# A change to a kernel

A Trainium2 kernel in Tile. Each change is traced through the code before it is run; then its result is given, and at the end why.

## The inputs

The reference program's inputs, by name, type and shape:

~~~text
L0_attn_a_x: float32 [4, 1024, 256]
L0_attn_a_kernel: float32 [3, 16, 256, 64]
L0_attn_a_WO: float32 [1, 1024, 256]
L0_attn_b_w_down_q: float32 [128, 256]
L0_attn_b_w_down_kv: float32 [128, 256]
L0_attn_b_w_up_q: float32 [1024, 128]
L0_attn_b_w_up_k: float32 [1024, 128]
L0_attn_b_w_up_v: float32 [1024, 128]
L0_attn_b_w_out: float32 [256, 1024]
L0_attn_b_ln_scale: float32 [256]
L0_attn_b_ln_bias: float32 [256]
L0_ffn_w1: float32 [256, 1024]
L0_ffn_b1: float32 [1024]
L0_ffn_w2: float32 [1024, 256]
L0_ffn_b2: float32 [256]
~~~

## The kernel

This version passes the check below.

~~~python
from contextlib import ExitStack
import concourse.bass as bass
import concourse.tile as tile
from concourse import mybir
from concourse.bass import ts
from concourse.masks import make_identity
from concourse._compat import with_exitstack
F32 = mybir.dt.float32
AF = mybir.ActivationFunctionType
ALU = mybir.AluOpType
AX = mybir.AxisListType
PSUM = bass.MemoryType.PSUM
P = 128
B, S, D = 4, 1024, 256
H, DH = 16, 64
F = 1024
NC = D // P
NT = S // P
NF = F // P
QB = 512
NQB = S // QB
TQ = QB // P
SQ = 32
NG = P // SQ
HB = 2
NHB = NT // HB
LAG = 4
NK = 2 * NT + 1
SENT = NG * HB * NK * SQ
POOL_DMA = 5
EPS = 1e-5
@with_exitstack
def hybrid_block_kernel(
    ctx: ExitStack,
    tc: tile.TileContext,
    x, wqkv_a, wo_a, wdq, wdkv, wuq, wuk, wuv, wo_b, ln_s, ln_b, w1, b1, w2, b2,
    rope_cos, rope_sin, out,
):
    nc = tc.nc
    ctx.enter_context(tc.manual_schedule())
    const = ctx.enter_context(tc.tile_pool(name="const", bufs=1))
    small = ctx.enter_context(tc.tile_pool(name="small", bufs=6))
    ps_sc = ctx.enter_context(tc.tile_pool(name="ps_sc", bufs=3, space=PSUM))
    ps_mm = ctx.enter_context(tc.tile_pool(name="ps_mm", bufs=2, space=PSUM))
    pool = lambda name, bufs: ctx.enter_context(tc.tile_pool(name=name, bufs=bufs))
    pp, tp, ptp, otp, tmp = pool("p", 2), pool("T", 2), pool("pT", 2), pool("oT", 1), pool("tmp", 1)
    lowp, highp, xnp, rp = pool("low", 2), pool("high", 2), pool("xn", 1), pool("rope", 2)
    qkp, vp, wp, wop = pool("qk", 2), pool("v", 2), pool("wp", 2), pool("wo", 2)
    xv = x.rearrange("(b t p) d -> b p t d", p=P, t=NT)
    ov = out.rearrange("(b t p) d -> b p t d", p=P, t=NT)
    xs = [const.tile([P, NT, D], F32, tag=f"x{b}", name=f"x{b}") for b in range(B)]
    for h in range(NQB):
        nc.sync.dma_start(xs[0][:, ts(h, TQ), :], xv[0, :, ts(h, TQ), :])
    ident = const.tile([P, P], F32, name="ident")
    make_identity(nc, ident)
    eps = const.tile([P, 1], F32, name="eps")
    nc.vector.memset(eps, EPS)
    b1_sb = const.tile([P, NF], F32, name="b1_sb")
    lns_sb = const.tile([P, NC], F32, name="lns_sb")
    lnb_sb = const.tile([P, NC], F32, name="lnb_sb")
    w1_sb = const.tile([P, NC, F], F32, name="w1_sb")
    w2_sb = const.tile([P, NF, D], F32, name="w2_sb")
    b2_sb = const.tile([P, D], F32, name="b2_sb")
    wd_sb = const.tile([P, 2, NC, P], F32, name="wd_sb")
    cos_sb = const.tile([P, S], F32, name="cos_sb")
    sin_sb = const.tile([P, S], F32, name="sin_sb")
    def load_rest():
        for b in range(1, B):
            nc.sync.dma_start(xs[b], xv[b])
        nc.gpsimd.dma_start(w1_sb, w1.rearrange("(c p) f -> p c f", p=P))
        nc.gpsimd.dma_start(w2_sb, w2.rearrange("(c p) d -> p c d", p=P))
        nc.gpsimd.dma_start(b2_sb, b2.partition_broadcast(P))
        for i, w in enumerate((wdq, wdkv)):
            nc.gpsimd.dma_start(wd_sb[:, i], w.rearrange("(c p) r -> p c r", p=P))
        for j in range(2):
            nc.gpsimd.dma_start(cos_sb[j * DH : (j + 1) * DH, :], rope_cos)
            nc.gpsimd.dma_start(sin_sb[j * DH : (j + 1) * DH, :], rope_sin)
        nc.gpsimd.dma_start(b1_sb, b1.rearrange("(c p) -> p c", p=P))
        nc.gpsimd.dma_start(lns_sb, ln_s.rearrange("(c p) -> p c", p=P))
        nc.gpsimd.dma_start(lnb_sb, ln_b.rearrange("(c p) -> p c", p=P))
    def scaling(name, blocks, again=False):
        where = {}
        for b, qb in blocks:
            for t in range(TQ):
                where[b, qb * TQ + t] = len(where)
        m = len(where)
        mv = const.tile([P, m, 2], F32, name=f"{name}_mv")
        rstd = const.tile([P, m], F32, name=f"{name}_rstd")
        shift = const.tile([P, m], F32, name=f"{name}_shift")
        more = const.tile([P, m], F32, name=f"{name}_more") if again else None
        def measure(b, t):
            stats = small.tile([P, 6], F32, tag="stats", name="stats")
            nc.vector.bn_stats(stats, xs[b][:, t, :])
            nc.vector.bn_aggr(mv[:, where[b, t], :], stats)
        def finish():
            nc.scalar.activation(rstd, mv[:, :, 1], AF.Sqrt, bias=eps)
            nc.vector.reciprocal(rstd, rstd)
            if again:
                nc.vector.tensor_mul(more, mv[:, :, 1], rstd)
                nc.vector.tensor_mul(more, more, rstd)
                nc.scalar.activation(more, more, AF.Sqrt, bias=eps)
                nc.vector.reciprocal(more, more)
            nc.vector.tensor_mul(shift, mv[:, :, 0], rstd)
            nc.vector.tensor_scalar_mul(shift, shift, -1.0)
        def get(b, t):
            i = slice(where[b, t], where[b, t] + 1)
            return shift[:, i], rstd[:, i], more[:, i] if again else None
        return measure, finish, {k: (lambda k=k: get(*k)) for k in where}
    def standardize(dst, src, shift, rstd):
        nc.scalar.activation(dst, src, AF.Identity, scale=rstd, bias=shift)
    def transposed(dst, src, c, affine=None):
        tr = ps_mm.tile([P, TQ, P], F32, tag="mm", name="tr")
        for t in range(TQ):
            nc.tensor.transpose(tr[:, t, :], src[:, t, ts(c, P)], ident)
        trf = tr.rearrange("p t q -> p (t q)")
        if affine is None:
            nc.scalar.copy(dst[:, c, :], trf)
        else:
            nc.scalar.activation(
                dst[:, c, :], trf, AF.Identity,
                scale=affine[0][:, c : c + 1], bias=affine[1][:, c : c + 1],
            )
    def paired(out, parts, first=True, last=True):
        for i, (lhsT, rhs) in enumerate(parts):
            for j in range(2):
                nc.tensor.matmul(
                    out[ts(j, DH)], lhsT[:, ts(j, DH)], rhs[j],
                    start=(first and i == 0), stop=(last and i == len(parts) - 1),
                )
    def attention(prep_batch, prep_pair, wo):
        pairs = [(b, pr) for b in range(B) for pr in range(NF)]
        steps = [(g, qs) for g in range(len(pairs)) for qs in range(NT)]
        n = len(steps)
        pieces, first = {}, []
        tiles, wos = {}, {}
        def load_out(g):
            wos[g] = wop.tile([P, D], F32, tag="wo", name="wo")
            nc.gpsimd.dma_start(wos[g], wo[ts(pairs[g][1], P), :])
        for g, (b, pr) in enumerate(pairs):
            for k, f in prep_batch(b) if pr == 0 else ():
                first.append(f) if g == 0 else pieces.setdefault(NT * g - 4 * NT + k, []).append(f)
            tiles[g], load, work = prep_pair(b, pr)
            if g < 2:
                first.insert(g, load)
            else:
                pieces.setdefault(NT * g - NT - 4, []).append(load)
            pieces.setdefault(NT * g - 1, []).append(lambda g=g: load_out(g))
            for k, f in work:
                first.append(f) if g == 0 else pieces.setdefault(NT * g - NT + k, []).append(f)
        av = {}
        sc, probs, total, T, pT, oT = {}, {}, {}, {}, {}, {}
        def scores(s):
            g, qs = steps[s]
            qT, kT = tiles[g]["qT"], tiles[g]["kT"]
            for j in range(2):
                sc[s, j] = ps_sc.tile([P, S], F32, tag="sc", name="sc")
            for m in range(S // 512):
                for j in range(2):
                    rows = slice(j * DH, (j + 1) * DH)
                    nc.tensor.matmul(
                        sc[s, j][:, ts(m, 512)], qT()[rows, ts(qs, P)], kT()[rows, ts(m, 512)],
                        start=True, stop=True,
                    )
        def exponentials(s, j):
            if j == 0:
                probs[s] = pp.tile([P, NK, NG, SQ], F32, tag="p", name="p")
                total[s] = small.tile([P, 2], F32, tag="total", name="total")
            nmax = small.tile([P, 1], F32, tag="nmax", name="nmax")
            nc.vector.tensor_reduce(nmax, sc[s, j], AX.X, ALU.max, negate=True)
            nc.scalar.activation(
                probs[s][:, ts(j, NT)].rearrange("p k c i -> p (k c i)"), sc.pop((s, j)), AF.Exp,
                bias=nmax, accum_out=total[s][:, j : j + 1],
            )
        def invert(s):
            t = total.pop(s)
            nc.vector.reciprocal(t, t)
            nc.scalar.copy(
                probs[s][:, 2 * NT].rearrange("p (j c) i -> p j (c i)", j=2),
                t.unsqueeze(2).to_broadcast([P, 2, DH]),
            )
        def turn(s):
            h, q = divmod(s, HB)
            if q == 0:
                T[h] = tp.tile([P, SENT], F32, tag="T", name="T").rearrange(
                    "p (c q k i) -> p c q k i", c=NG, q=HB, k=NK
                )
            nc.vector.transpose(
                T[h][:, :, q, :, :].rearrange("p c k i -> p k c i"), probs.pop(s)
            )
        squares = [(a, c) for a in range(NG) for c in range(NG)]
        def send(h, engine, which):
            if h not in pT:
                pT[h] = ptp.tile([P, SENT], F32, tag="pT", name="pT").rearrange(
                    "p (a q k i) -> p a q k i", a=NG, q=HB, k=NK
                )
            for a, c in which:
                engine.dma_start(pT[h][ts(c, SQ), a], T[h][ts(a, SQ), c])
        def weigh(h, part):
            v = tiles[HB * h // NT]["v"]()
            if part == 0:
                av[h] = ps_mm.tile([P, HB * P], F32, tag="mm", name="av")
            half = range(part * NT // 2, (part + 1) * NT // 2)
            paired(
                av[h], [(v[:, k], [pT[h][:, :, :, j * NT + k, :] for j in range(2)]) for k in half],
                first=(part == 0), last=(part == 1),
            )
            if part == 1:
                got = tmp.tile([P, HB * P], F32, tag="sums", name="sums")
                nc.scalar.copy(got, av.pop(h))
                oT[h] = otp.tile([P, HB * P], F32, tag="oT", name="oT")
                nc.gpsimd.tensor_tensor(
                    oT[h].rearrange("p (q a i) -> p a q i", a=NG, i=SQ),
                    got.rearrange("p (a q i) -> p a q i", a=NG, i=SQ),
                    pT.pop(h)[:, :, :, 2 * NT, :],
                    op=ALU.mult,
                )
        def project(h):
            g, t0 = divmod(HB * h, NT)
            b, pr = pairs[g]
            po = ps_mm.tile([P, HB, D], F32, tag="mm", name="po")
            for t in range(HB):
                paired(po[:, t, :], [(oT[h][:, ts(t, P)], [wos[g]] * 2)])
            oT.pop(h)
            got = tmp.tile([P, HB, D], F32, tag="tmp", name="got")
            nc.scalar.copy(got, po)
            xd = xs[b][:, t0 : t0 + HB, :]
            nc.gpsimd.tensor_add(xd, xd, got)
        def steps_with(others):
            for k, f in others:
                pieces.setdefault(k, []).append(f)
            for s in range(-1, n + LAG + 1):
                h, part = divmod(s - LAG, HB)
                ahead = 0 <= s + 1 < n
                if 0 <= s < n:
                    invert(s)
                if ahead:
                    scores(s + 1)
                    exponentials(s + 1, 0)
                if part == 0 and 0 <= s // HB - 1 < n // HB:
                    send(s // HB - 1, nc.gpsimd, squares[len(squares) - POOL_DMA :])
                    T.pop(s // HB - 1)
                if part == 0 and 0 <= h - 1 < n // HB:
                    project(h - 1)
                if 0 <= h < n // HB:
                    weigh(h, part)
                if ahead:
                    exponentials(s + 1, 1)
                if 0 <= s < n:
                    turn(s)
                if part == 1 and 0 <= s < n:
                    send(s // HB, nc.sync, squares[: len(squares) - POOL_DMA])
                for f in pieces.get(s, ()):
                    f()
        return first, steps_with
    blocks = [(b, qb) for b in range(B) for qb in range(NQB)]
    class Rows:
        def __init__(self, name, sets, again=False):
            self.finish, self.get, self.by = [], {}, {}
            for i, which in enumerate(sets):
                measure, finish, get = scaling(f"{name}{i}", which, again)
                self.finish.append(finish)
                self.get.update(get)
                self.by.update({k: measure for k in get})
        def measure(self, n, t):
            b, t = blocks[n][0], blocks[n][1] * TQ + t
            self.by[b, t](b, t)
        def factors(self, n, t):
            return self.get[blocks[n][0], blocks[n][1] * TQ + t]()
    def ffn(rows, store):
        xn, hT, gT, po = {}, {}, {}, {}
        def normed(n):
            b, qb = blocks[n]
            xn[n] = xnp.tile([P, TQ, D], F32, tag="xn", name="xn")
            for t in range(TQ):
                xt = xs[b][:, qb * TQ + t, :]
                standardize(xn[n][:, t, :], xt, *rows.factors(n, t)[:2])
                nc.gpsimd.tensor_add(xt, xt, b2_sb)
        def turned(n):
            hT[n] = lowp.tile([P, NC, QB], F32, tag="low", name="hT")
            for c in range(NC):
                transposed(hT[n], xn[n], c)
        def up(n, f):
            if f == 0:
                gT[n] = tp.tile([P, SENT], F32, tag="T", name="gT")[
                    :, : NF * QB
                ].rearrange("p (f q) -> p f q", f=NF)
            ph = ps_sc.tile([P, QB], F32, tag="sc", name="ph")
            for c in range(NC):
                nc.tensor.matmul(
                    ph, w1_sb[:, c, ts(f, P)], hT[n][:, c, :],
                    start=(c == 0), stop=(c == NC - 1),
                )
            nc.scalar.activation(gT[n][:, f, :], ph, AF.Gelu, bias=b1_sb[:, f : f + 1])
        def down(n, t):
            b, qb = blocks[n]
            if t % 2 == 0:
                po[n] = ps_mm.tile([P, 2, D], F32, tag="mm", name="po")
            for f in range(NF):
                nc.tensor.matmul(
                    po[n][:, t % 2, :], gT[n][:, f, ts(t, P)], w2_sb[:, f, :],
                    start=(f == 0), stop=(f == NF - 1),
                )
            if t % 2:
                t0 = qb * TQ + t - 1
                xd = xs[b][:, t0 : t0 + 2, :]
                nc.vector.tensor_add(xd, xd, po[n])
                if store:
                    nc.sync.dma_start(ov[b, :, t0 : t0 + 2, :], xd)
        return normed, turned, up, down
    def ffn_between(rows, store, n_steps, nxt=None, prologue=(), ramp=None):
        normed, turned, up, down = ffn(rows, store)
        prologue = list(prologue)
        n = n_steps
        ends = [(n - 20 + i, lambda i=i: rows.measure(i // TQ, i % TQ)) for i in range(2 * TQ)]
        ends += [(n - 2, lambda: rows.finish[0]()), (n - 2, lambda: normed(0)), (n - 1, lambda: turned(0))]
        ends += [(n - 1 + (0, 0, 0, 1, 2, 2, 3, 3)[f], lambda f=f: up(0, f)) for f in range(NF)]
        ends += [(n, lambda: normed(1))]
        ends += [(n + 1, lambda m=m, t=t: rows.measure(m, t)) for m in range(2, 6) for t in range(TQ)]
        ends += [(n + 2, lambda: rows.finish[1]()), (n + 3, lambda: turned(1)), (n + 4, lambda: down(0, 0))]
        def rest():
            for t in range(1, TQ):
                down(0, t)
            for m in range(1, len(blocks)):
                for f in range(NF):
                    up(m, f)
                    if f == 1 and m + 1 < len(blocks):
                        normed(m + 1)
                    if f == 2 and m == 1:
                        for i in range(2 * TQ):
                            rows.measure(6 + i // TQ, i % TQ)
                    if f == 3 and nxt:
                        for t in range(TQ):
                            nxt.measure(m - 1, t) if m <= 6 else None
                    if f == 4 and m == 3:
                        rows.finish[2]()
                        if nxt:
                            nxt.finish[0]()
                    for _ in range((0, 0, 0, 0, 1, 1, 2, 2)[m]):
                        if prologue:
                            prologue.pop(0)()
                if m + 1 < len(blocks):
                    turned(m + 1)
                    for t in range(TQ):
                        down(m, t)
            while prologue:
                prologue.pop(0)()
            if nxt:
                nxt.finish[1]()
            else:
                for t in range(TQ):
                    down(len(blocks) - 1, t)
        last = [(t - 1, lambda t=t: down(len(blocks) - 1, t)) for t in range(TQ)]
        if nxt:
            last += [
                (12 + 2 * i, lambda i=i: nxt.measure(6 + i // TQ, i % TQ)) for i in range(2 * TQ)
            ] + [(30, lambda: nxt.finish[2]())]
        return ends, rest, last
    def layer_a():
        scale_a = 1.0 / (DH * DH * H)
        hTs = {}
        rows = Rows("a", (blocks[:1], blocks[1:2], blocks[2:]))
        def batch_a(b):
            work = []
            for qb in range(NQB):
                k = {}
                def straight(t, b=b, k=k, qb=qb):
                    if t == 0 and b == 0:
                        for i in range(TQ):
                            rows.measure(qb, i)
                        rows.finish[qb]()
                    if t == 0:
                        k["xn"] = xnp.tile([P, TQ, D], F32, tag="xn", name="xn")
                    standardize(
                        k["xn"][:, t, :], xs[b][:, qb * TQ + t, :],
                        *rows.factors(NQB * b + qb, t)[:2],
                    )
                def turned(c, b=b, k=k, qb=qb):
                    if c == 0:
                        p, tag = ((lowp, "low"), (highp, "high"))[qb]
                        hTs[b, qb] = p.tile([P, NC, QB], F32, tag=tag, name="hT")
                    transposed(hTs[b, qb], k["xn"], c)
                work += [(10 * qb + t, lambda t=t, f=straight: f(t)) for t in range(TQ)]
                work += [(10 * qb + 5 + 2 * c, lambda c=c, f=turned: f(c)) for c in range(NC)]
            return work
        def pair_a(b, pr):
            made = {}
            def load():
                w = made["w"] = wp.tile([P, 3, NC, P], F32, tag="w", name="w")
                for i in (1, 0, 2):
                    nc.gpsimd.dma_start(
                        w[:, i], wqkv_a[i, :, ts(pr, P)].rearrange("(c p) f -> p c f", p=P)
                    )
            def qk(i, qb):
                name = ("qT", "kT")[i]
                if qb == 0:
                    made[name] = qkp.tile([P, S], F32, tag=name, name=name)
                pq = ps_mm.tile([P, QB], F32, tag="mm", name="pq")
                paired(pq, [
                    (made["w"][:, i, c, :], [hTs[b, qb][:, c, :]] * 2) for c in range(NC)
                ])
                dst = made[name][:, ts(qb, QB)]
                if i == 0:
                    nc.scalar.mul(dst, pq, scale_a)
                else:
                    nc.scalar.copy(dst, pq)
            def values(m):
                if m == 0:
                    made["v"] = vp.tile([P, NT, P], F32, tag="v", name="v")
                pv = ps_mm.tile([P, 2, P], F32, tag="mm", name="pv")
                for t in range(2):
                    qb, tt = divmod(2 * m + t, TQ)
                    paired(pv[:, t, :], [
                        (hTs[b, qb][:, c, ts(tt, P)], [made["w"][:, 2, c, :]] * 2)
                        for c in range(NC)
                    ])
                nc.scalar.copy(made["v"][:, ts(m, 2), :], pv)
            work = [(5 - 4 * i + 2 * qb, lambda i=i, qb=qb: qk(i, qb)) for i in (1, 0) for qb in range(NQB)]
            work += [(5 + 2 * m, lambda m=m: values(m)) for m in range(NT // 2)]
            return {name: lambda name=name: made[name] for name in ("qT", "kT", "v")}, load, work
        later = [(4 + i, lambda i=i: rows.measure(2 + i // TQ, i % TQ)) for i in range(6 * TQ)]
        later += [(4 + 6 * TQ, lambda: rows.finish[2]())]
        first, steps = attention(batch_a, pair_a, wo_a)
        return first, lambda others: steps(later + others)
    def layer_b(rows):
        scale_b = 1.0 / 8.0
        cs = {}
        def batch_b(b):
            work = []
            for qb in range(NQB):
                k = {}
                def first(t, b=b, k=k, qb=qb):
                    if t == 0:
                        if b:
                            k["x1"] = xnp.tile([P, TQ, D], F32, tag="xn", name="x1")
                        else:
                            k["x1"] = ptp.tile([P, SENT], F32, tag="pT", name="x1")[
                                :, : TQ * D
                            ].rearrange("p (t d) -> p t d", t=TQ)
                    xt = xs[b][:, qb * TQ + t, :]
                    standardize(k["x1"][:, t, :], xt, *rows.factors(NQB * b + qb, t)[:2])
                    nc.gpsimd.tensor_add(xt, xt, k["x1"][:, t, :])
                def second(t, b=b, k=k, qb=qb):
                    x1 = k["x1"][:, t, :]
                    nc.scalar.mul(x1, x1, rows.factors(NQB * b + qb, t)[2])
                def turned(c, k=k):
                    if c == 0:
                        k["hT"] = lowp.tile([P, NC, QB], F32, tag="low", name="hT")
                    transposed(k["hT"], k["x1"], c, affine=(lns_sb, lnb_sb))
                def down(i, k=k, qb=qb):
                    if qb == 0:
                        cs[b, i] = highp.tile([P, NC, QB], F32, tag="high", name=f"c{i}").rearrange(
                            "p c q -> p (c q)"
                        )
                    pc = ps_mm.tile([P, QB], F32, tag="mm", name="pc")
                    paired(pc, [(wd_sb[:, i, c, :], [k["hT"][:, c, :]] * 2) for c in range(NC)])
                    nc.scalar.copy(cs[b, i][:, ts(qb, QB)], pc)
                work += [(10 * qb + t, lambda t=t, f=first: f(t)) for t in range(TQ)]
                work += [(10 * qb + t + 2, lambda t=t, f=second: f(t)) for t in range(TQ)]
                work += [(10 * qb + 7 + 2 * c, lambda c=c, f=turned: f(c)) for c in range(NC)]
                work += [(3 * NT + 1 - 2 * i, lambda i=i, f=down: f(i)) for i in range(2)]
            return work
        def pair_b(b, pr):
            made = {}
            def load():
                w = made["w"] = wp.tile([P, 3, NC, P], F32, tag="w", name="w")[:, :, 0, :]
                for i, up in enumerate((wuq, wuk, wuv)):
                    nc.gpsimd.dma_start(w[:, i], up[:, ts(pr, P)])
            def qk(i, qb):
                pq = ps_mm.tile([P, QB], F32, tag="mm", name="pq")
                paired(pq, [(made["w"][:, i, :], [cs[b, i][:, ts(qb, QB)]] * 2)])
                straight = rp.tile([P, QB], F32, tag="straight", name="straight")
                made[i, qb] = straight
                nc.scalar.mul(straight, pq, (scale_b, 1.0)[i])
            def rotate(i, qb):
                name, cols = ("qT", "kT")[i], ts(qb, QB)
                if qb == 0:
                    made[name] = qkp.tile([P, S], F32, tag=name, name=name)
                straight, dst = made[i, qb], made[name][:, cols]
                nc.gpsimd.tensor_mul(dst, straight, cos_sb[:, cols])
                nc.gpsimd.tensor_mul(straight, straight, sin_sb[:, cols])
                for r in range(2):
                    nc.gpsimd.dma_start(dst[r::2], straight[1 - r :: 2], accum_op=ALU.add)
            def values(qb):
                if qb == 0:
                    made["v"] = vp.tile([P, NT, P], F32, tag="v", name="v")
                pv = ps_mm.tile([P, TQ, P], F32, tag="mm", name="pv")
                for t in range(TQ):
                    lhsT = cs[b, 1][:, ts(qb * TQ + t, P)]
                    paired(pv[:, t, :], [(lhsT, [made["w"][:, 2, :]] * 2)])
                nc.scalar.copy(made["v"][:, ts(qb, TQ), :], pv)
            work = []
            for i in (1, 0):
                for qb in range(NQB):
                    k = 3 - 4 * i + 2 * qb
                    work += [(k, lambda i=i, qb=qb: qk(i, qb))]
                    work += [(k + 1, lambda i=i, qb=qb: rotate(i, qb))]
            work += [(5 + 2 * qb, lambda qb=qb: values(qb)) for qb in range(NQB)]
            return {name: lambda name=name: made[name] for name in ("qT", "kT", "v")}, load, work
        return attention(batch_b, pair_b, wo_b)
    n_steps = B * NF * NT
    sets = (blocks[:2], blocks[2:6], blocks[6:])
    first_a, steps_a = layer_a()
    rows_b = Rows("b", sets, again=True)
    first_b, steps_b = layer_b(rows_b)
    end_a, rest_a, ramp_b = ffn_between(Rows("f", sets), False, n_steps, rows_b, first_b)
    end_b, rest_b, _ = ffn_between(Rows("g", sets), True, n_steps)
    for f in first_a[:2]:
        f()
    load_rest()
    for f in first_a[2:]:
        f()
    steps_a(end_a)
    rest_a()
    steps_b(ramp_b + end_b)
    rest_b()
def _rope_tables():
    import numpy as np
    base = 10000.0
    inv_freq = 1.0 / base ** (np.arange(0, DH, 2, dtype=np.float32) / DH)
    freqs = np.outer(np.arange(S, dtype=np.float32), inv_freq)
    cos = np.concatenate([np.cos(freqs), np.cos(freqs)], -1)[:, ::2]
    sin = np.concatenate([np.sin(freqs), np.sin(freqs)], -1)[:, ::2]
    cos = np.repeat(cos.T, 2, axis=0)
    sin = np.repeat(sin.T, 2, axis=0)
    sin[1::2] *= -1.0
    return cos.astype(np.float32), sin.astype(np.float32)
def kernel(**inputs):
    import numpy as np
    import concourse.bacc as bacc
    from concourse.bass_utils import run_bass_kernel_spmd
    given = {k: np.asarray(v) for k, v in inputs.items()}
    a, b, f = "L0_attn_a_", "L0_attn_b_", "L0_ffn_"
    cos, sin = _rope_tables()
    laid = {
        "x": given[a + "x"].reshape(B * S, D),
        "wqkv_a": given[a + "kernel"].transpose(0, 2, 1, 3).reshape(3, D, F),
        "wo_a": given[a + "WO"][0].reshape(DH, H, D).transpose(1, 0, 2).reshape(F, D),
        "wdq": given[b + "w_down_q"].T,
        "wdkv": given[b + "w_down_kv"].T,
        "wuq": given[b + "w_up_q"].T,
        "wuk": given[b + "w_up_k"].T,
        "wuv": given[b + "w_up_v"].T,
        "wo_b": given[b + "w_out"].T,
        "ln_s": given[b + "ln_scale"],
        "ln_b": given[b + "ln_bias"],
        "w1": given[f + "w1"],
        "b1": given[f + "b1"],
        "w2": given[f + "w2"],
        "b2": given[f + "b2"],
        "rope_cos": cos,
        "rope_sin": sin,
    }
    nc = bacc.Bacc("TRN2", target_bir_lowering=False, num_devices=1)
    arrays, args = {}, []
    for name, v in laid.items():
        arrays[f"in_{name}"] = v = np.ascontiguousarray(v)
        args.append(
            nc.dram_tensor(f"in_{name}", v.shape, mybir.dt.from_np(v.dtype), kind="ExternalInput").ap()
        )
    args.append(nc.dram_tensor("out_0", (B * S, D), F32, kind="ExternalOutput").ap())
    with tile.TileContext(nc) as tc:
        hybrid_block_kernel(tc, *args)
    r = run_bass_kernel_spmd(nc, [arrays], core_ids=[0])
    return r.results[0]["out_0"].reshape(B, S, D)
~~~

## The check

Each version is built for the chip and then run in the instruction-level simulator with its race detector on. The run must end, and the outputs must be finite and agree with the reference within bounds. A version can fail by a data race, a semaphore race, a deadlock, NaN or inf, wrong values, a read of memory that it has not written, or a refusal by the build. The simulator fills memory that was never written with NaN and refuses most reads of bytes that still belong to an earlier tile. Tile gives a tile its slot at its first write; tiles of one tag take their slots in the order in which the code first writes them, while other ready work may be reordered; a deadlock over slots is found when the kernel is built.

## Change 1, to the kernel above

~~~diff
--- before.py
+++ after.py
@@ -146,7 +146,7 @@
                 pieces.setdefault(NT * g - NT - 4, []).append(load)
             pieces.setdefault(NT * g - 1, []).append(lambda g=g: load_out(g))
             for k, f in work:
-                first.append(f) if g == 0 else pieces.setdefault(NT * g - NT + k, []).append(f)
+                first.append(f) if g == 0 else pieces.setdefault(max(NT * g - NT + k, -1), []).append(f)
         av = {}
         sc, probs, total, T, pT, oT = {}, {}, {}, {}, {}, {}
         def scores(s):
@@ -187,7 +187,10 @@
             nc.vector.transpose(
                 T[h][:, :, q, :, :].rearrange("p c k i -> p k c i"), probs.pop(s)
             )
-        squares = [(a, c) for a in range(NG) for c in range(NG)]
+        squares = [
+            ((a + 2 * i) % NG, (c + 2 * (i ^ x)) % NG)
+            for x in range(2) for a in range(2) for c in range(2) for i in range(2)
+        ]
         def send(h, engine, which):
             if h not in pT:
                 pT[h] = ptp.tile([P, SENT], F32, tag="pT", name="pT").rearrange(
@@ -462,38 +465,43 @@
         def pair_b(b, pr):
             made = {}
             def load():
-                w = made["w"] = wp.tile([P, 3, NC, P], F32, tag="w", name="w")[:, :, 0, :]
+                made["w"] = wp.tile([P, 3, NC, P], F32, tag="w", name="w")
                 for i, up in enumerate((wuq, wuk, wuv)):
-                    nc.gpsimd.dma_start(w[:, i], up[:, ts(pr, P)])
-            def qk(i, qb):
+                    nc.gpsimd.dma_start(made["w"][:, i, 0, :], up[:, ts(pr, P)])
+            def change_over():
+                w = made["w"][:, :2].rearrange("p i c (f r) -> p i c f r", r=2)
+                for r in range(2):
+                    nc.gpsimd.tensor_copy(w[:, :, 1, :, r], w[:, :, 0, :, 1 - r])
+            def qk(i, qb, turned):
                 pq = ps_mm.tile([P, QB], F32, tag="mm", name="pq")
-                paired(pq, [(made["w"][:, i, :], [cs[b, i][:, ts(qb, QB)]] * 2)])
-                straight = rp.tile([P, QB], F32, tag="straight", name="straight")
-                made[i, qb] = straight
-                nc.scalar.mul(straight, pq, (scale_b, 1.0)[i])
+                paired(pq, [(made["w"][:, i, turned, :], [cs[b, i][:, ts(qb, QB)]] * 2)])
+                name = ("qT", "kT")[i]
+                if turned:
+                    dst = made[i, qb] = rp.tile([P, QB], F32, tag="turned", name="turned")
+                else:
+                    if qb == 0:
+                        made[name] = qkp.tile([P, S], F32, tag=name, name=name)
+                    dst = made[name][:, ts(qb, QB)]
+                nc.scalar.mul(dst, pq, (scale_b, 1.0)[i])
             def rotate(i, qb):
-                name, cols = ("qT", "kT")[i], ts(qb, QB)
-                if qb == 0:
-                    made[name] = qkp.tile([P, S], F32, tag=name, name=name)
-                straight, dst = made[i, qb], made[name][:, cols]
-                nc.gpsimd.tensor_mul(dst, straight, cos_sb[:, cols])
-                nc.gpsimd.tensor_mul(straight, straight, sin_sb[:, cols])
-                for r in range(2):
-                    nc.gpsimd.dma_start(dst[r::2], straight[1 - r :: 2], accum_op=ALU.add)
+                dst, turned = made[("qT", "kT")[i]][:, ts(qb, QB)], made[i, qb]
+                nc.gpsimd.tensor_mul(dst, dst, cos_sb[:, ts(qb, QB)])
+                nc.gpsimd.tensor_mul(turned, turned, sin_sb[:, ts(qb, QB)])
+                nc.gpsimd.tensor_add(dst, dst, turned)
             def values(qb):
                 if qb == 0:
                     made["v"] = vp.tile([P, NT, P], F32, tag="v", name="v")
                 pv = ps_mm.tile([P, TQ, P], F32, tag="mm", name="pv")
                 for t in range(TQ):
                     lhsT = cs[b, 1][:, ts(qb * TQ + t, P)]
-                    paired(pv[:, t, :], [(lhsT, [made["w"][:, 2, :]] * 2)])
+                    paired(pv[:, t, :], [(lhsT, [made["w"][:, 2, 0, :]] * 2)])
                 nc.scalar.copy(made["v"][:, ts(qb, TQ), :], pv)
-            work = []
+            work = [(-2, change_over)]
             for i in (1, 0):
                 for qb in range(NQB):
                     k = 3 - 4 * i + 2 * qb
-                    work += [(k, lambda i=i, qb=qb: qk(i, qb))]
-                    work += [(k + 1, lambda i=i, qb=qb: rotate(i, qb))]
+                    work += [(k + m, lambda i=i, qb=qb, m=m: qk(i, qb, m)) for m in range(2)]
+                    work += [(k + 2, lambda i=i, qb=qb: rotate(i, qb))]
             work += [(5 + 2 * qb, lambda qb=qb: values(qb)) for qb in range(NQB)]
             return {name: lambda name=name: made[name] for name in ("qT", "kT", "v")}, load, work
         return attention(batch_b, pair_b, wo_b)
@@ -522,7 +530,7 @@
     sin = np.concatenate([np.sin(freqs), np.sin(freqs)], -1)[:, ::2]
     cos = np.repeat(cos.T, 2, axis=0)
     sin = np.repeat(sin.T, 2, axis=0)
-    sin[1::2] *= -1.0
+    sin[0::2] *= -1.0
     return cos.astype(np.float32), sin.astype(np.float32)
 def kernel(**inputs):
     import numpy as np
~~~

### Trace

**Step 1. Hunks.**
- `max(NT * g - NT + k, -1)`: clamps the step key of pair work.
- `squares`: a new order of the 16 (a, c) blocks. `send` takes the first 11 on `nc.sync` and the last 5 on `nc.gpsimd`; buffers T and pT.
- `load`: keeps the whole [P, 3, NC, P] tile and fills plane 0 of the c axis. `change_over`: new GpSimd copies into plane 1, for i = 0, 1.
- `qk`: a third argument; the plain product goes to qT/kT, the turned one to `rp` tag "turned". One more "mm" PSUM tile per (i, qb).
- `rotate`: three GpSimd operations replace two and two accumulating DMAs, in place on qT/kT.
- `values`: reads `made["w"][:, 2, 0, :]`.
- `work`: change_over at -2, qk at k and k+1, rotate at k+2.
- `sin[0::2]` is negated instead of `sin[1::2]`.

**Step 2. Clamp.** The loop is `for s in range(-1, n + LAG + 1)`, so key -2 would never run. For g = 1, change_over has 8 - 8 - 2 = -2, which becomes -1. `pieces[-1]` then holds load_out(0), change_over(1), qk(1, 0, 0), in append order, because `work = [(-2, change_over)]` comes first. For g = 2 the key is 6, for g = 31 it is 238. Layer A's smallest k is 5 - 4 = 1, so the clamp does nothing there. For g = 0 everything goes to `first` in list order.

**Step 3. Are all 16 squares sent once?** a' = (a + 2i) % 4 fixes a by parity and i by its half; c' fixes c and i^x, hence x. Sixteen tuples map to sixteen distinct pairs. The first are (0,0), (2,2), (0,1), (2,3); the last is (3,1). The slices 0..10 and 11..15 still partition them, so each pT block gets exactly one write.

**Step 4. Weights: who writes the bytes read?** `load` writes `[:, i, 0, :]` for i = 0, 1, 2. change_over views `[:, :2]` as p i c f r and copies `[:, :, 0, :, 1 - r]` to `[:, :, 1, :, r]`, each [128, 2, 64] with element step 2. Both r together fill all 128 columns of plane 1 for i = 0, 1. qk reads i in {0, 1}, planes 0 and 1; values reads i = 2, plane 0. Plane 1 of i = 2 stays unwritten and unread. The copy is SBUF to SBUF on GpSimd, with partitions from dim 0, so it is legal.

Order: load(g) is at key 8g - 12, change_over at 8g - 10, first turned read at 8g - 8. For g = 0 and 1 the loads sit at `first[0]` and `first[1]`. The tag has 2 slots: load(g) needs the reads of g - 2 finished, the last at 8(g-2) - 8 + 7 = 8g - 17. That is earlier.

**Step 5. Rotation values.** Formerly row 0 received x1 times sin row 1 (negated), and row 1 received x0 times sin row 0. Now turned row 0 is x1, since weight columns are swapped in pairs, times sin row 0, now negative; turned row 1 is x0 times positive sin. sin rows 2f and 2f+1 have equal magnitude through `np.repeat`. DH is 64, so pairs stay aligned in both halves. Both products get the same `(scale_b, 1.0)[i]`. The results are the same: x0 cos - x1 sin and x1 cos + x0 sin.

**Step 6. Is rotate late for scores?** Keys relative to 8g - 8: kT qk at -1, 0, rotate 1; then 1, 2, rotate 3. qT: 3, 4, rotate 5; then 5, 6, rotate 7. scores(8g) is emitted in step 8g - 1, relative 7, before that step's pieces. So rotate(0, 1) is emitted after scores(8g). Does scores(8g) read those columns? It reads `qT()[rows, ts(qs, P)]` with qs = 0, columns 0..127, in half 0, rotated at 5. Columns 512 onward are first read by scores(8g + 4), emitted at step 8g + 3. All of kT is final at relative 3. This one closes with four steps to spare.

**Step 7. qT/kT slots.** kT(g) is first written at step 8g - 9, by `nc.scalar.mul`, one step earlier than before. The slot belonged to g - 2, whose last scores is 8g - 9, emitted in step 8g - 10. The older tile's readers are already in the PE stream. qT(g) comes later still.

**Step 8. "turned" slots.** One tile is made at k+1 and read at k+2, and the next is made at k+3. Where key 1 holds both rotate(1, 0) and qk(1, 1, 0), rotate was appended first. Two slots of the former size suffice.

**Step 9. PSUM "mm", two slots.** Turned qk falls on even steps, where `weigh` part 0 has opened av until the odd step. Can three be live? At an even step: project's po, then av, then pq. po is drained by `nc.scalar.copy(got, po)`, emitted earlier; its tmp slot waits on an older GpSimd add. pq takes po's slot, and its own drain, `nc.scalar.mul`, waits only for its matmuls and for the turned slot. At the odd step av closes. Batch transposes and downs have odd keys (7 + 2c + 10qb; 3NT + 1 - 2i), so they do not join the even steps. At most two are live.

**Step 10. Opening of layer B.** `last` puts down(7, t) at steps -1..2, with po open over -1..0 and over 1..2. New pq at steps 0 and 2 uses the other slot. In step 2 turn(2) may take gT[7]'s T slot, so VectorE may wait for down(7, 3) on the PE. Before it on the PE now stands qk(1, 1, 1). Does that need VectorE work behind turn(2)? Its slot was freed by the step 0 `tensor_add` or by a ScalarE drain, and its drain writes a turned slot last read by an earlier rotate. ScalarE's exponentials(3) need reductions issued before turn(2). No cycle forms.

**Step 11. Prologue.** first_b grows from 36 to 41 entries; the pops at m = 4..7 allow 48. Batch entries keep their positions, so finish[0] at m = 3 still precedes them. The last work runs at m = 7, with only `up` around it, which uses ps_sc.

**Step 12. GpSimd neighbours.** The three operations of rotate act element by element on the same partitions. The Trainium skill's GPSIMD page warns of stale reads only when one core reads partitions another core wrote in the preceding Pool instruction. Here core k reads only its own 16, and Tile supplies the waits, between these GpSimd operations as well as on ScalarE's writes and the load DMAs. The removed DMAs leave no hand-written wait behind. None of the operands is in PSUM.

**Step 13. Weighing.** No fault was found. The riskiest new access is the PE's read of turned weights for g = 1; the clamp to -1 and change_over standing first in `work` close it. The next is the late rotate(0, 1), closed by `ts(qs, P)` with qs = 0. Remaining risk lies in slot timing at the layer boundary. The forecast is a pass.

Verdict before the run: it passes the check (chance of passing: 90 in 100).

### Result

The version passed the check. It also gave the right result on a Trainium2 chip.

## Why change 1 passed

A near version read memory that it had not written, or went out of bounds:

~~~text
RuntimeError: Attempt to read data for sbuf tensor w_13700 (id: 1993) accessed memory that's potentially conflicting with
  - w_12184 (line 391, id: 1797)
~~~

From that version to this one:

~~~diff
--- before.py
+++ after.py
@@ -147,5 +147,5 @@
             pieces.setdefault(NT * g - 1, []).append(lambda g=g: load_out(g))
             for k, f in work:
-                first.append(f) if g == 0 else pieces.setdefault(NT * g - NT + k, []).append(f)
+                first.append(f) if g == 0 else pieces.setdefault(max(NT * g - NT + k, -1), []).append(f)
         av = {}
         sc, probs, total, T, pT, oT = {}, {}, {}, {}, {}, {}
~~~

The easiest place to break was the new `work = [(-2, change_over)]` for pair 1 of layer B. Its key is 8 - 8 - 2 = -2, but the only reader of `pieces` is `for s in range(-1, n + LAG + 1)` with `pieces.get(s, ())`, so an entry at -2 is dropped silently. `max(NT * g - NT + k, -1)` moves it to -1. There it stands before `qk(1, 0, 0)`, and a step before the first turned read at 0.

The near version differs only in that clamp. Pair 1's `change_over` never ran, so plane 1 of its "w" tile was never written, while `qk(i, qb, 1)` read `made["w"][:, i, turned, :]`. The message reports a read of `w_13700` conflicting with `w_12184`, two tiles named "w". Likely these are pair 1's tile and an older one that had the same slot. Pair 0 is safe through `first`, and later pairs have keys from 6 up. The rule is in the code: a key below the loop's first step never runs. The message shows the consequence.

The trace in hindsight. The forecast was right. Step 2 decided it: it computed -2, named the loop's start and saw the clamp's effect; step 4 added that plane 1 has no other writer. Recounted: 16 distinct squares, 41 prologue entries against 48 pops, keys 8g - 12, 8g - 10 and 8g - 8, and four steps between `rotate(0, 1)` and its first reader. The pass settles for the simulator the doubts over PSUM slots and the layer boundary in steps 9 and 10. The chip's right result is a separate observation and agrees with it.

To carry over. When a change adds work at an earlier offset in a table of steps, compute the smallest key for the first pair that uses the table and compare it with the loop's first step. A key that the loop never visits drops the writer without an error, and its reader then meets old bytes.
